# Graph network with attention, gated recurrence, hyperbolic and spectral passes over 4096 nodes

A Trainium2 kernel in raw Bass, and a series of changes to it. Each change is traced through the code, then its result is given.

Each engine runs its own program inside one `nc.Block()`, and counting semaphores are the only order between engines. The sync engine streams the adjacency matrix in `G` = 8 slots, in the first pass waiting on `freed[g]` before each load and raising `loaded[g]` after it. In the first pass the vector engine normalises `x` into `H`, splits the edge values `V` into three bf16 parts in `V19`, and turns each adjacency group into sign masks that alternate between two buffers, `mask_pos[g % 2]` and `mask_neg[g % 2]`. The tensor engine transposes `H`, computes the edge values, and multiplies `V19` by the masks into PSUM banks. The scalar engine copies those banks to `HT`, `V` and `sums`, and later passes reuse the same slots for attention, hyperbolic and spectral products.

## The inputs

The reference program's inputs, by name, type and shape:

~~~text
x: float32 [4096, 128]
adj: float32 [4096, 4096]
L0_gnn_gat_W: float32 [3, 128, 128]
L0_gnn_gat_a: float32 [3, 256, 1]
L0_gnn_edge_Wih: float32 [384, 128]
L0_gnn_edge_Whh: float32 [384, 128]
L0_gnn_edge_bih: float32 [384]
L0_gnn_edge_bhh: float32 [384]
L0_gnn_node_Wih: float32 [384, 128]
L0_gnn_node_Whh: float32 [384, 128]
L0_gnn_node_bih: float32 [384]
L0_gnn_node_bhh: float32 [384]
L1_gnn_weight: float32 [128, 128]
L1_gnn_bias: float32 [128]
L2_gnn_W: float32 [128, 128]
L2_gnn_attn_src: float32 [1, 128]
L2_gnn_attn_dst: float32 [1, 128]
L3_gnn_evals: float32 [4096]
L3_gnn_t: float32 [1]
~~~

## The kernel

This version passes the check below. Parts that the changes do not touch are left out, as marked.

~~~python
from contextlib import ExitStack, nullcontext
import concourse.bass as bass
from concourse import mybir
F32 = mybir.dt.float32
BF16 = mybir.dt.bfloat16
I32 = mybir.dt.int32
ALU = mybir.AluOpType
ACT = mybir.ActivationFunctionType
AX = mybir.AxisListType
P = 128
N = 4096
C = 128
T = N // P
CH = 512
Q = N // CH
B = CH // P
G = T // B
SLOT = B * CH
HALF = N // 2
HEADS = 3
N_LOADS = 18
STEPS = 2 * T
HRING = 5
FAR = 3e38
BIG = 1e30
FAR_UNIT = 2.0 ** 64
STEEP = 2.0 ** 126
NEAR_UNIT = 2.0 ** -64
TINY = 1e-15
MAXNORM = 1.0 - 1e-5
CLIP = 1.0 - 2.0 ** -23
SLOPE = 0.2
LINKS_3, LINKS_5 = 54, 13
NEG0 = 32
VC = 1 + 3 * 2 * HEADS
class Chain:
    def __init__(self, engine, sem):
        self.engine, self.sem, self.at, self.n = engine, sem, 0, 0
    def __call__(self, instruction):
        self.n += 1
        instruction.then_inc(self.sem, 1)
        self.engine.wait_ge(self.sem, self.at + self.n)
    def also(self, instruction):
        self.n += 1
        instruction.then_inc(self.sem, 1)
    def enter(self, i, per):
        self.kept, self.per = self.at + self.n, per
        self.at, self.n = i * per + self.kept, 0
    def leave(self, times):
        assert self.n == self.per, (self.n, self.per)
        self.at, self.n = self.kept + times * self.per, 0
class Count:
    def __init__(self):
        self.at, self.n = 0, 0
    def __call__(self):
        self.n += 1
        return self.at + self.n
    def enter(self, i, per):
        self.kept, self.per = self.at + self.n, per
        self.at, self.n = i * per + self.kept, 0
    def leave(self, times):
        assert self.n == self.per, (self.n, self.per)
        self.at, self.n = self.kept + times * self.per, 0
def s_flat(s, i):
    return s[:, 3 * i:3 * i + 3, :].rearrange("p a t -> p (a t)")
def build(nc, x, adj, adjT, diag, gatW, gatWT, gata, wih, whh, bih, bhh, w1, bias1, w2, att_s, att_d,
          evals, t_in, ident_in, notI_in, sel_in, out):
    PASS_EDGES, PASS_MAX, PASS_HYP, PASS_GATMAX, PASS_SPEC, PASS_BACK = range(6)
    used = [8 * p + 8 * (p > PASS_MAX) for p in range(6)]
    ctx = ExitStack()
    with ctx:
        def sb(name, shape, dt=F32):
            return ctx.enter_context(nc.sbuf_tensor(name, shape, dt))
        def sem(name):
            return ctx.enter_context(nc.semaphore(name))
        banks = [ctx.enter_context(nc.psum_tensor(f"bank{i}", [P, CH], F32)) for i in range(8)]
# ... lines 77 to 93 left out
        X = at(64, T, C)
        R = 80
        H = at(R, T, C)
        HT = at(R + 16, N)
# ... lines 98 to 102 left out
        V, VR = at(R + 90, T, 2 * HEADS), at(R + 91, T, 2 * HEADS)
        V19 = at(R + 92, T, VC, dt=BF16)
        gw = at(R + 104, HEADS * C)
        NM, DEN = at(R + 105.5, 2, T * HEADS), at(R + 106.25, 2, T * HEADS)
# ... lines 107 to 125 left out
        TMP = at(R + 48, T, C)
        ACC = at(R + 64, T, C)
# ... lines 128 to 144 left out
        U = sb("U", [P, 2 * HEADS])
# ... lines 146 to 165 left out
        sup_d = nc.dram_tensor("sup_d", (P, CH + N), F32, kind="Internal").ap()
        hT_d = nc.dram_tensor("hT_d", (P, N), F32, kind="Internal").ap()
        e_d = nc.dram_tensor("e_d", (2 * HEADS, N), F32, kind="Internal").ap()
        nm_d = nc.dram_tensor("nm_d", (HEADS * T, P), F32, kind="Internal").ap()
        mask_d = nc.dram_tensor("mask_d", (STEPS, P, HALF), BF16, kind="Internal").ap()
        gat_d = nc.dram_tensor("gat_d", (3 * T, P), F32, kind="Internal").ap()
        names = """const_loaded edge_rows_ready src_second_broadcast hw_turned hw_turn_copied sums_copied
             first_dst_loaded first_loaded second_broadcast x_added gru_scaled ln_factors
            squares_ready dve_chain signed_chain plain_chain edge_values_scaled blocks_cleared edge_rows_turned
            ln_var ln_sd h_ready tiles_turned turn_copied u_ready v_ready v_copied v19_ready masks_ready diagonal_ready
            support_copied support_stored edge_cols_summed edges_stored flag_ready
            e_broadcast logits_ready logits_used row_max_final den_scaled den_ready nm_turned nm_rows_ready
            nm_stored hw_ready hw_copied probs_ready probs_free heads_ready exponents_ready att_copied
            gates_done gate_r gate_z gate_n_in gate_n gru_out gru_turned mx_done mx_copied norms_ready
            norms_rooted tanh_in tanh_out log_in log_out tangent_ready chunk_evacuated chunk_turned
            chunk_stored acc_used gat_cols_turned gat_rows_ready gat_rows_stored src_broadcast gat_max_done
            dst_loaded den_cleared gat_slope_ready gat_logit_ready gat_exp_ready gat_w_ready gat_w_free even_mask_ready
            even_mask_stored odd_mask_stored den_out den_turned exp_in exp_out ready_to_store out_stored ones_ready hT_stored
            last_exponents_ready depths_ready no_edge_ready sums_cleared
            pool_settled pe_settled act_settled dve_settled""".split()
        S = {n: sem(n) for n in names}
        loaded = [sem(f"tile_loaded{i}") for i in range(G)]
        gat_loaded = [sem(f"gat_loaded{i}") for i in range(G)]
        nm_loaded = [sem(f"nm_loaded{i}") for i in range(2)]
        heads_loaded = [sem(f"heads_loaded{i}") for i in range(HRING)]
        cells_loaded = [sem(f"cells_loaded{i}") for i in range(Q // 2)]
        x_loaded = [sem(f"x_loaded{i}") for i in range(4)]
        freed = [sem(f"tile_freed{i}") for i in range(G)]
        x_v = x.rearrange("(t p) c -> p t c", p=P)
        out_v = out.rearrange("(t p) c -> p t c", p=P)
        natural = adj.rearrange("(r p) j -> p r j", p=P)
        streams = {PASS_EDGES: adjT, PASS_HYP: adjT, PASS_SPEC: adj, PASS_BACK: adjT}
        def diagonal_blocks(slot):
            step = CH + P
            return arena[:, slot * SLOT:slot * SLOT + B * step].rearrange("p (b k) -> p b k", k=step)[:, :, 0:P]
        def settle(engine, name):
            engine.sem_inc(S[name], 1)
        block = ctx.enter_context(nc.Block())
        @block.sync
        def _(sp):
            def load(p, i, g, src):
                sp.wait_ge(freed[g], i + (used[p] + 1))
                sp.dma_start(groups[g], src).then_inc(loaded[g], 16)
            for k in range(4):
                sp.dma_start(X[:, G * k:G * k + G, :], x_v[:, G * k:G * k + G, :]).then_inc(x_loaded[k], 16)
            for dst, src in ((ident[:], ident_in), (gwT, gatWT), (ga[:], gata), (not_i[:], notI_in[:, 7 * P:8 * P])):
                sp.dma_start(dst, src).then_inc(S["first_loaded"], 16)
            for g in range(G):
                sp.sem_inc(freed[g], 1)
            for p in range(6):
                if p == PASS_MAX:
                    v = adjT.rearrange("(t p) i -> p t i", p=P)
                    for half in range(2):
                        with sp.Fori(0, 4) as i:
                            for g in range(G):
                                n = used[p] + half * 8 + g // 4 + 1
                                for slot, dst, src in (
                                        (g % 4, ring[g % 4], natural[:, bass.ds(i * G + g, 1), half * HALF:(half + 1) * HALF]
                                         .rearrange("p r j -> p (r j)")),
                                        (4 + g % 4, groups[4 + g % 4], v[:, B * g:B * g + B, bass.ds(i * CH + half * 4 * CH, CH)])):
                                    sp.wait_ge(freed[slot], i * 2 + n)
                                    sp.dma_start(dst, src).then_inc(loaded[slot], 16)
                    for n in range(STEPS):
                        half, t, slot = n // T, n % T, n % HRING
                        if n < HRING:
                            sp.wait_ge(freed[slot], used[PASS_HYP] + 1)
                        else:
                            sp.wait_ge(S["heads_ready"], HEADS * (n - HRING + 1))
# ... lines 234 to 236 left out
                elif p == PASS_GATMAX:
                    sp.wait_ge(S["even_mask_stored"], 16 * (STEPS // 2))
                    sp.wait_ge(S["odd_mask_stored"], 16 * (STEPS // 2))
                    for n in range(STEPS):
                        sp.wait_ge(freed[n % G], n // G + used[p] + 1)
                        sp.dma_start(not_positive[n % G], mask_d[n]).then_inc(loaded[n % G], 16)
                    for n in range(STEPS):
                        half, t, slot = n // T, n % T, n % G
                        if n < G:
                            sp.wait_ge(freed[slot], used[PASS_SPEC] + 1)
                        else:
                            sp.wait_ge(S["gat_w_ready"], n - G + 1)
                        sp.dma_start(ring[slot], adjT[t * P:(t + 1) * P, half * HALF:(half + 1) * HALF])\
                            .then_inc(gat_loaded[slot], 16)
                elif p in (PASS_SPEC, PASS_BACK):
                    for n in range(STEPS):
# ... lines 253 to 255 left out
                        else:
                            sp.wait_ge(freed[slot], used[p] + n // G + 1)
                        sp.dma_start(ring[slot], streams[p][t * P:(t + 1) * P, half * HALF:(half + 1) * HALF])\
                            .then_inc(loaded[slot], 16)
                else:
                    v = streams[p].rearrange("(t p) i -> p t i", p=P)
# ... lines 262 to 265 left out
        def _(pool):
# ... lines 267 to 276 left out
            for dst, src in loads:
                pool.dma_start(dst, src).then_inc(S["const_loaded"], 16)
            pool.wait_ge(S["turn_copied"], G)
            pool.dma_start(hT_d, HT).then_inc(S["hT_stored"], 16)
            pool.wait_ge(S["edge_rows_ready"], 1)
            for part in range(2):
# ... lines 283 to 287 left out
            def broadcast(first_row, half, place, signal):
                for h in range(HEADS):
                    pool.dma_start(e_bc[:, place * HEADS + h, :],
                                   e_d[first_row + h, half * HALF:(half + 1) * HALF].partition_broadcast(P))\
                        .then_inc(S[signal], 16)
# ... lines 293 to 297 left out
            for half in range(2):
# ... lines 299 to 303 left out
                for q in range(B * half, B * half + B):
                    for g in range(G):
                        if g == q:
                            pool.wait_ge(loaded[4 + q % 4], 16 * (used[PASS_MAX] + 2 * q + q // 4 + 1))
                            d = diagonal_blocks(4 + q % 4)
                            pool.tensor_tensor(d, d, not_i[:].unsqueeze(1).broadcast_to([P, B, P]), ALU.mult)\
# ... lines 310 to 327 left out
            for half in range(2):
                for h in range(HEADS):
                    if half == 0 and h == HEADS - 1:
                        pool.wait_ge(S["hw_turned"], G)
                    if half == 1:
                        pool.wait_ge(freed[5 + h], used[PASS_HYP] + 1)
                    pool.dma_start(nm_bc[half][h], nm_v[h, half * HALF:(half + 1) * HALF].partition_broadcast(P))\
                        .then_inc(nm_loaded[half], 16)
# ... lines 336 to 338 left out
            for i in range(Q // 2):
                pool.dma_start(HT[:, pieces[i]], hT_d[:, pieces[i]]).then_inc(cells_loaded[i], 16)
            pool.wait_ge(S["probs_free"], HEADS * STEPS + 4)
            pool.wait_ge(S["support_stored"], 16 * Q)
# ... lines 343 to 369 left out
        def _(pe):
            pe.wait_ge(S["first_loaded"], 64)
            pe.wait_ge(S["ones_ready"], 1)
            turned = [0]
            def turn(l):
                for k in range(G):
                    pe.wait_ge(S["h_ready"], G * l + k + 1)
                    if turned[0] >= 2:
                        pe.wait_ge(S["turn_copied"], turned[0] - 1)
                    for b in range(B):
                        last = pe.transpose(banks[turned[0] % 2][:, b * P:(b + 1) * P], H[:, B * k + b, :], ident[:])
                    last.then_inc(S["tiles_turned"], 1)
                    turned[0] += 1
                    yield k
# ... lines 384 to 389 left out
                    last = pe.matmul(banks[2 + k % 2][:, b * P:(b + 1) * P], HT[:, t * P:(t + 1) * P], w,
                                     start=True, stop=True)
                last.then_inc(S["mx_done"], 1)
            def turn_chunk(q, u):
                pe.wait_ge(S["chunk_evacuated"], q + (8 * u + 1))
                for b in range(B):
                    last = pe.transpose(banks[1][:, b * P:(b + 1) * P], chunk[:, b * P:(b + 1) * P], ident[:])
                last.then_inc(S["chunk_turned"], 1)
            for h in range(HEADS):
                last = pe.matmul(banks[4][:, 2 * h:2 * h + 2], gwT[:, h * C:(h + 1) * C], ga[:, 2 * h:2 * h + 2],
                                 start=True, stop=True)
            last.then_inc(S["u_ready"], 1)
            pe.wait_ge(S["u_ready"], 2)
            def edge_values(k):
                pe.wait_ge(S["turn_copied"], k + 1)
                if k >= 2:
                    pe.wait_ge(S["v_copied"], k - 1)
                for t in range(B * k, B * k + B):
                    last = pe.matmul(banks[5 + k % 2][:, 6 * t:6 * t + 6], HT[:, t * P:(t + 1) * P], U[:], start=True, stop=True)
                last.then_inc(S["v_ready"], 1)
            def edge_group(q, g):
                plus, minus = banks[(3, 0)[q % 2]], banks[(4, 1)[q % 2]]
                if q == 0:
                    pe.wait_ge(S["v19_ready"], g + 1)
                pe.wait_ge(S["masks_ready"], q * (2 * G) + 2 * (g + 1))
                for b in range(B):
                    t = B * g + b
                    first, end = t == 0, t == T - 1
                    pe.matmul(plus[0:VC, :], V19[:, t, :], mask_pos[g % 2][:, b, :], start=first, stop=end)
                    last = pe.matmul(minus[NEG0:NEG0 + VC, :], V19[:, t, :], mask_neg[g % 2][:, b, :],
                                     start=first, stop=end)
                last.then_inc(freed[g], 1)
            for k in turn(0):
                if k:
                    edge_values(k - 1)
                if k >= 3:
                    edge_group(0, k - 3)
            edge_values(G - 1)
            pe.wait_ge(S["const_loaded"], 16 * N_LOADS)
            def edge_columns(q):
                pe.wait_ge(S["sums_copied"], 2 * q + 2)
                for t in range(B * q, B * q + B):
                    last = pe.matmul(banks[6][:, 8 * t:8 * t + 7], sums[:, t * P:(t + 1) * P], sel[:, 0:7], start=True, stop=True)
                last.then_inc(S["edge_cols_summed"], 1)
            for q in range(Q):
                for g in range(G - 3 if q == 0 else 0, G):
                    edge_group(q, g)
                    if g == 2 and q:
                        edge_columns(q - 1)
            edge_columns(Q - 1)
            for part in range(2):
                pe.wait_ge(S["edge_values_scaled"], part + 1)
                last = pe.transpose(banks[7][0:HEADS * T, part * P:(part + 1) * P], nmf[:, part, :], ident[:])
            last.then_inc(S["edge_rows_turned"], 1)
            pe.sem_inc(S["support_copied"], 1)
            for q in range(Q):
                pe.wait_ge(S["support_copied"], q + 1)
                for g in range(G):
                    pe.wait_ge(loaded[4 + g % 4], 16 * (used[PASS_MAX] + 2 * q + g // 4 + 1))
                    if g == q:
                        pe.wait_ge(S["diagonal_ready"], q + 1)
                    for b in range(B):
                        t = B * g + b
                        last = pe.matmul(banks[2][:], H[:, t, :], groups[4 + g % 4][:, b, :], start=(t == 0), stop=(t == T - 1))
                    last.then_inc(freed[4 + g % 4], 1)
            pe.wait_ge(S["den_ready"], 2)
            pe.transpose(banks[0][0:HEADS * T, 0:P], nmf[:, 2, :], ident[:]).then_inc(S["nm_turned"], 1)
            pe.wait_ge(S["support_copied"], Q + 1)
            def turn_group(k):
                if k >= 2:
                    pe.wait_ge(S["hw_turn_copied"], k - 1)
                for b in range(B):
                    last = pe.transpose(banks[3 + k % 2][:, b * P:(b + 1) * P], H[:, B * k + b, :], ident[:])
                last.then_inc(S["hw_turned"], 1)
            turn_group(0)
            turn_group(1)
            for k in range(G):
                pe.wait_ge(S["hw_turn_copied"], k + 1)
                for t in range(B * k, B * k + B):
                    if t >= 2:
                        pe.wait_ge(S["hw_copied"], t - 1)
                    pe.matmul(banks[1 + t % 2][:, 0:HEADS * C], hT_pair[k % 2][:, (t - B * k) * P:(t - B * k + 1) * P], gw,
                              start=True, stop=True).then_inc(S["hw_ready"], 1)
                if k + 2 < G:
                    turn_group(k + 2)
# ... lines 475 to 482 left out
            def gates(q, cell):
# ... lines 484 to 496 left out
                pe.matmul(bank[2][:], wx[cell][:, 2 * C:], xin, start=True, stop=True)
                pe.matmul(bank[3][:], wh[cell][:, 2 * C:], HT[:, chunk_q], start=True, stop=True).then_inc(S["gates_done"], 1)
            def turn_gru(q):
                pe.wait_ge(S["gru_out"], min(2 * q + 3, 2 * Q))
                for b in range(B):
                    last = pe.transpose(banks[3][:, b * P:(b + 1) * P], so[q % 2][:, b * P:(b + 1) * P], ident[:])
                last.then_inc(S["gru_turned"], 1)
# ... lines 504 to 515 left out
            def turn_normalised(q):
                pe.wait_ge(S["h_ready"], q + (2 * G + 1))
                for b in range(B):
                    last = pe.transpose(banks[5][:, b * P:(b + 1) * P], h4[:, b, :], ident[:])
                last.then_inc(S["tiles_turned"], 1)
            def project_chunk(q):
                pe.wait_ge(S["turn_copied"], q + (2 * G + 1))
                for b in range(B):
                    last = pe.matmul(banks[6][:, b * P:(b + 1) * P], hT4[:, b * P:(b + 1) * P], w2s[:], start=True, stop=True)
                last.then_inc(S["mx_done"], 1)
            def hyperbolic(q, first):
                if not first:
                    pe.wait_ge(S["chunk_evacuated"], q)
                for g in range(G):
# ... lines 530 to 533 left out
                    elif g == 7:
                        project_chunk(q - 1)
                    pe.wait_ge(loaded[g], q * 16 + 16 * (used[PASS_HYP] + 1))
                    for b in range(B):
                        last = pe.matmul(banks[0][:], M1[:, B * g + b, :], groups[g][:, b, :],
                                         start=(g == 0 and b == 0), stop=(g == G - 1 and b == B - 1))
                    last.then_inc(freed[g], 1)
                turn_chunk(q, 0)
            hyperbolic(0, True)
# ... lines 543 to 553 left out
            def turn_quarter(half, b):
                q = B * half + b
                pe.wait_ge(S["chunk_evacuated"], 8 + q + 1)
                if q >= 2:
                    pe.wait_ge(S["chunk_stored"], Q + q - 1)
                for k in range(B):
                    last = pe.transpose(banks[2 + b % 2][:, k * P:(k + 1) * P], out_c[:, b * CH + k * P:b * CH + (k + 1) * P], ident[:])
                last.then_inc(S["chunk_turned"], 1)
            def turn_denominators(half):
                pe.wait_ge(S["den_out"], half + 1)
                if half:
                    pe.wait_ge(S["acc_used"], half)
                for k in range(B):
                    last = pe.transpose(banks[4][:, k * P:(k + 1) * P], den_c[:, k * P:(k + 1) * P], ident[:])
                last.then_inc(S["den_turned"], 1)
# ... lines 569 to 599 left out
            def stream(p, u, stationary):
                for n in range(STEPS):
# ... lines 602 to 608 left out
                    if t == 0 and (u, half) == (3, 1):
                        pe.wait_ge(S["chunk_stored"], 3 * Q)
                    pe.wait_ge(loaded[slot], 16 * (used[p] + n // G + 1))
                    for b in range(B):
                        last = pe.matmul(banks[B * half + b][:], stationary[:, t, :], ring[slot][:, b * CH:(b + 1) * CH],
                                         start=(t == 0), stop=(t == T - 1))
                    last.then_inc(freed[slot], 1)
                    if 3 <= t < 3 + B:
                        if half:
# ... lines 618 to 622 left out
            for b in range(B):
                turn_result(3, 1, b)
        @block.scalar
        def _(act):
            def root(l, q):
                act.wait_ge(S["ln_var"], q + (G * l + 1))
                act.activation(ln[:, 1, :], ln[:, 0, :], ACT.Sqrt).then_inc(S["ln_sd"], 1)
            def turn_copy(l, k):
                act.wait_ge(S["tiles_turned"], G * l + k + 1)
                act.activation(HT[:, k * CH:(k + 1) * CH], banks[(G * l + k) % 2][:], ACT.Copy)\
                    .then_inc(S["turn_copied"], 1)
            def evacuate(q, p, u):
                act.wait_ge(freed[G - 1], q + (used[p] + 2))
                act.activation(chunk, banks[0][:], ACT.Copy).then_inc(S["chunk_evacuated"], 1)
                act.wait_ge(S["chunk_turned"], q + (8 * u + 1))
            def copy_values(k):
                act.wait_ge(S["v_ready"], k + 1)
                act.activation(V[:, B * k:B * k + B, :].rearrange("p t v -> p (t v)"),
                               banks[5 + k % 2][:, 6 * B * k:6 * B * k + 6 * B], ACT.Copy).then_inc(S["v_copied"], 1)
            for q in range(Q):
                root(0, q)
                if q == 0:
                    act.wait_ge(S["u_ready"], 1)
                    act.activation(U[:], banks[4][:, 0:6], ACT.Copy).then_inc(S["u_ready"], 1)
                else:
                    turn_copy(0, q - 1)
                if q >= 2:
                    copy_values(q - 2)
            turn_copy(0, Q - 1)
            copy_values(Q - 2)
            copy_values(Q - 1)
            act.wait_ge(S["sums_cleared"], 1)
            for q in range(Q):
                cols = slice(q * CH, (q + 1) * CH)
                act.wait_ge(freed[G - 1], q + 2)
                act.activation(sums[0:VC, cols], banks[(3, 0)[q % 2]][0:VC, :], ACT.Copy).then_inc(S["sums_copied"], 1)
                act.activation(sums[NEG0:NEG0 + VC, cols], banks[(4, 1)[q % 2]][NEG0:NEG0 + VC, :], ACT.Copy,
                               accum_out=negatives[NEG0:NEG0 + VC, q:q + 1]).then_inc(S["sums_copied"], 1)
            act.wait_ge(S["edge_rows_turned"], 1)
            act.activation(edge_rows, banks[7][0:HEADS * T, 0:2 * P], ACT.Copy).then_inc(S["edge_rows_ready"], 1)
            roots, tanhs, logs = Count(), Count(), Count()
            def row_root(s_, a, b_):
                act.wait_ge(S["norms_ready"], roots())
                act.activation(s_[:, b_, :], s_[:, a, :], ACT.Sqrt).then_inc(S["norms_rooted"], 1)
            def row_tanh(s_, a, b_):
                act.wait_ge(S["tanh_in"], tanhs())
                act.activation(s_[:, b_, :], s_[:, a, :], ACT.Tanh).then_inc(S["tanh_out"], 1)
            def row_log(s_):
                act.wait_ge(S["log_in"], logs())
                act.activation(s_[:, 11, :], s_[:, 11, :], ACT.Ln).then_inc(S["log_out"], 1)
            row_root(s, 13, 13)
            row_tanh(s, 14, 14)
            for part in range(4):
                with act.Fori(0, 2) as i:
                    for g in range(G):
                        if g % 2 == 0:
                            slot = (g + 1) % 4
                            act.wait_ge(loaded[slot], i * 32 + 16 * (used[PASS_MAX] + 4 * part + (g + 1) // 4 + 1))
                            if part in (0, 3):
                                act.wait_ge(S["blocks_cleared"], i * G + (2 * G * (part // 3) + g + 2))
# ... lines 683 to 695 left out
                        if g in (1, 6):
                            with act.If(i) if part == 0 else nullcontext():
                                if g == 1:
                                    act.wait_ge(freed[G - 1], i * 2 + (used[PASS_MAX] + 4 * part + 1))
                                    act.activation(sup_c, banks[2][:], ACT.Copy).then_inc(S["support_copied"], 1)
                                else:
                                    act.wait_ge(S["support_stored"], i * 16 + 2 * part * 16)
                                    settle(act, "act_settled")
            act.wait_ge(freed[G - 1], used[PASS_HYP] + 1)
            act.activation(sup_c, banks[2][:], ACT.Copy).then_inc(S["support_copied"], 1)
            act.wait_ge(S["row_max_final"], 1)
            act.activation(s_flat(s, 0), s_flat(s, 0), ACT.Exp).then_inc(S["den_scaled"], 1)
# ... lines 708 to 712 left out
            act.wait_ge(S["nm_turned"], 1)
            act.activation(rows[:], banks[0][0:HEADS * T, 0:P], ACT.Copy).then_inc(S["nm_rows_ready"], 1)
            for t in range(T):
                act.wait_ge(S["hw_ready"], t + 1)
                act.activation(hW[:, t, :], banks[1 + t % 2][:, 0:HEADS * C], ACT.Copy).then_inc(S["hw_copied"], 1)
            act.wait_ge(S["flag_ready"], 1)
            signed = act.value_load(flag_i[NEG0:NEG0 + 1, 0:1], min_val=0, max_val=1)
            def copy_heads(half):
                act.wait_ge(S["probs_free"], HEADS * T * (half + 1) + 4)
                for b in range(B):
                    last = act.activation(attT[half][:, b * CH:(b + 1) * CH], banks[B * half + b][:], ACT.Copy, scale=1.0 / HEADS)
                last.then_inc(S["att_copied"], 1)
# ... lines 725 to 742 left out
            def scale_chunk(q):
                act.wait_ge(S["gru_turned"], q + 1)
                if q:
                    act.wait_ge(S["x_added"], q)
                for b in range(B):
                    last = act.activation(x_add[:, b * C:(b + 1) * C], banks[3][:, b * C:(b + 1) * C], ACT.Copy,
                                          scale=dg[:, B * q + b:B * q + b + 1])
                last.then_inc(S["gru_scaled"], 1)
            def relu_chunk(q):
                act.wait_ge(S["ln_factors"], q + 1)
                for b in range(B):
                    t = B * q + b
                    last = act.activation(H[:, t, :], X[:, t, :], ACT.Relu, bias=ln[:, 2, b:b + 1], scale=ln[:, 1, b:b + 1])
                last.then_inc(S["h_ready"], 1)
                act.wait_ge(S["h_ready"], G + q + 1)
# ... lines 758 to 791 left out
            def project_copy(k):
                act.wait_ge(S["mx_done"], k + 1)
                act.activation(M1[:, B * k:B * k + B, :].rearrange("p b c -> p (b c)"), banks[2 + k % 2][:], ACT.Copy)\
                    .then_inc(S["mx_copied"], 1)
                act.wait_ge(S["mx_copied"], k + 1)
                row_squares(5, M1, k)
# ... lines 798 to 808 left out
            with act.Fori(0, Q) as q:
                for c, per in ((roots, 2), (tanhs, 2), (logs, 1)):
                    c.enter(q, per)
                evacuate(q, PASS_HYP, 0)
                act.activation(acc4.rearrange("p b c -> p (b c)"), banks[1][:], ACT.Copy).then_inc(S["chunk_stored"], 1)
                row_root(s4, 3, 4)
                row_root(s4, 5, 6)
# ... lines 816 to 819 left out
                act.wait_ge(S["tiles_turned"], q + (2 * G + 1))
                act.activation(hT4, banks[5][:], ACT.Copy).then_inc(S["turn_copied"], 1)
                act.wait_ge(S["mx_done"], q + (G + 1))
                act.activation(M2[:, bass.ds(q * B, B), :].rearrange("p b c -> p (b c)"), banks[6][:], ACT.Copy)\
# ... lines 824 to 826 left out
            act.wait_ge(S["gat_cols_turned"], 2)
            act.activation(rows[0:T, :], banks[2][0:T, 0:P], ACT.Copy).then_inc(S["gat_rows_ready"], 1)
            act.wait_ge(S["gat_cols_turned"], 3)
            act.wait_ge(S["gat_rows_stored"], 16)
            act.activation(rows[0:2 * T, :], banks[2][0:2 * T, 0:P], ACT.Copy).then_inc(S["gat_rows_ready"], 1)
            act.wait_ge(S["first_dst_loaded"], 32)
            def slopes(n):
# ... lines 834 to 840 left out
            def copy_out(half):
                act.wait_ge(S["gat_w_free"], T * (half + 1))
                if half:
                    act.wait_ge(S["chunk_turned"], Q + B)
                for b in range(B):
                    act.activation(out_c[:, b * CH:(b + 1) * CH], banks[((0, 1, 2, 3), (5, 6, 7, 0))[half][b]][:], ACT.Copy)\
                        .then_inc(S["chunk_evacuated"], 1)
# ... lines 848 to 855 left out
            def store_quarter(q):
                act.wait_ge(S["chunk_turned"], q + (8 + 1))
                act.activation(ACC[:, q * B:q * B + B, :].rearrange("p b c -> p (b c)"), banks[2 + q % 2][:], ACT.Copy)\
                    .then_inc(S["chunk_stored"], 1)
            def store_denominators(half):
                act.wait_ge(S["den_turned"], half + 1)
                act.activation(s[:, 6, T // 2 * half:T // 2 * (half + 1)].rearrange("p (b k) -> p b k", b=B),
                               banks[4][:].rearrange("p (k b z) -> p b k z", k=B, b=B)[:, :, :, 0], ACT.Copy).then_inc(S["acc_used"], 1)
            slopes(0)
            slopes(1)
# ... lines 866 to 900 left out
            def copy_result(p, u, half):
                act.wait_ge(freed[G - 1], used[p] + B * (half + 1) + 1)
                act.wait_ge(S["chunk_turned"], 8 * u + B * half)
                for b in range(B):
                    act.activation(out_c[:, b * CH:(b + 1) * CH], banks[B * half + b][:], ACT.Copy)\
                        .then_inc(S["chunk_evacuated"], 1)
            def scale_result(half):
                for q in range(B * half, B * half + B):
                    act.wait_ge(S["chunk_turned"], 8 * 2 + q + 1)
                    for k in range(B):
                        last = act.activation(M1[:, B * q + k, :], banks[B * half + q % 2][:, k * C:(k + 1) * C], ACT.Copy,
                                              scale=s[:, 7, B * q + k:B * q + k + 1])
                    last.then_inc(S["chunk_stored"], 1)
# ... lines 914 to 919 left out
        def _(dve):
# ... lines 921 to 923 left out
            def sc(i):
                return s[:, i, :]
            def ts(o, a, s1, s2, op0, op1=ALU.bypass):
                ch(v.tensor_scalar(o, a, s1, s2, op0, op1) if s2 is not None else v.tensor_scalar(o, a, s1, None, op0))
            def tt(o, a, b_, op):
                ch(v.tensor_tensor(o, a, b_, op))
            def x_tile(q, b):
                return X[:, bass.ds(q * B + b, 1), :].rearrange("p b c -> p (b c)")
            def variances(l, q):
                settle(dve, "dve_settled")
                for b in range(B):
                    (ch if b == B - 1 else ch.also)(v.bn_stats(bn[:, b, :], x_tile(q, b)))
                settle(dve, "dve_settled")
                for b in range(B):
                    (ch if b == B - 1 else ch.also)(v.bn_aggr(mv[:, b, :], bn[:, b, :]))
                v.tensor_scalar(ln[:, 0, :], mv[:, :, 1], 1e-5, None, ALU.add).then_inc(S["ln_var"], 1)
            def factors(l, q, last=True):
                r, nb = ln[:, 1, :], ln[:, 2, :]
                dve.wait_ge(S["ln_sd"], q + (G * l + 1))
# ... lines 943 to 947 left out
                ch(v.scalar_tensor_tensor(r, ln[:, 3, :], 1.5, r, ALU.add, ALU.mult))
                final = v.scalar_tensor_tensor(nb, mv[:, :, 0], -1.0, r, ALU.mult, ALU.mult)
                if last:
                    final.then_inc(S["ln_factors"], 1)
                    dve.wait_ge(S["ln_factors"], q + (1 if l == 1 else Q + 1))
                else:
                    ch(final)
            def normalise(l, q, h_of):
                r, nb = ln[:, 1, :], ln[:, 2, :]
                factors(l, q, last=False)
                for b in range(B):
                    (ch if b == B - 1 else ch.also)(v.tensor_scalar(h_of[:, b, :], x_tile(q, b), r[:, b:b + 1], nb[:, b:b + 1],
                                                                    ALU.mult, ALU.add))
                v.tensor_scalar(h_of, h_of, 0.0, None, ALU.max).then_inc(S["h_ready"], 1)
                dve.wait_ge(S["h_ready"], q + (G * l + 1))
            ch(v.memset(V19, 1.0))
            v.memset(sums, 0.0).then_inc(S["sums_cleared"], 1)
            def split_values(k):
                dve.wait_ge(S["v_copied"], k + 1)
                tiles = slice(B * k, B * k + B)
                for part in range(3):
                    src = V[:, tiles, :] if part == 0 else VR[:, tiles, :]
                    dst = V19[:, tiles, 1 + 6 * part:7 + 6 * part]
                    if part < 2:
                        ch(v.tensor_copy(dst, src))
                        tt(VR[:, tiles, :], src, dst, ALU.subtract)
                    else:
                        v.tensor_copy(dst, src).then_inc(S["v19_ready"], 1)
            def edge_masks(q, g):
                dve.wait_ge(loaded[g], q * 16 + 16)
                if q == g:
                    d = diagonal_blocks(g)
                    ch(v.tensor_tensor(d, d, not_i[:].unsqueeze(1).broadcast_to([P, B, P]), ALU.mult))
                if g >= 2:
                    dve.wait_ge(freed[g - 2], q + 2)
                elif q:
                    dve.wait_ge(freed[g + 6], q + 1)
                v.tensor_scalar(mask_pos[g % 2], groups[g], 0.0, None, ALU.is_gt).then_inc(S["masks_ready"], 1)
                v.tensor_scalar(mask_neg[g % 2], groups[g], 0.0, None, ALU.is_lt)\
                    .then_inc(S["masks_ready"], 1)
            for q in range(Q):
                if q % 2 == 0:
                    dve.wait_ge(x_loaded[q // 2], 16)
                variances(0, q)
                if q == 2:
                    dve.wait_ge(S["first_loaded"], 64)
                if q >= 2:
                    edge_masks(0, q - 2)
                normalise(0, q, H[:, B * q:B * q + B, :])
                if q >= 2:
                    split_values(q - 2)
            split_values(Q - 2)
            edge_masks(0, Q - 2)
            split_values(Q - 1)
            edge_masks(0, Q - 1)
            for q in range(1, Q):
                for g in range(G):
                    edge_masks(q, g)
            dve.wait_ge(S["const_loaded"], 16 * N_LOADS)
            dve.wait_ge(freed[G - 1], Q + 1)
            dve.wait_ge(S["edge_cols_summed"], Q)
            linear = banks[6][:, 0:8 * T].rearrange("p (t k) -> p t k", k=8)[:, :, 0:7]
            ch(v.tensor_copy(ecol[:, :, 0:7], linear))
            ch(v.scalar_tensor_tensor(ecol[:, :, 0:7], ecol[:, :, 0:7], SLOPE, linear, ALU.mult, ALU.max))
            edge_values = nmf[:].rearrange("p a (h t) -> p a t h", h=HEADS)
            v.tensor_scalar(edge_values[:, 0], ecol[:, :, 0:HEADS], -NEAR_UNIT, None, ALU.mult).then_inc(S["edge_values_scaled"], 1)
            tt(ecol[:, :, 4:7], ecol[:, :, 4:7], ecol[:, :, 0:HEADS], ALU.subtract)
            v.tensor_scalar(edge_values[:, 1], ecol[:, :, 4:7], -NEAR_UNIT, None, ALU.mult).then_inc(S["edge_values_scaled"], 1)
            at_count = slice(NEG0, NEG0 + 1)
            dve.wait_ge(S["sums_copied"], 2 * Q)
            ch(v.tensor_reduce(flag[at_count, :], negatives[at_count, :], AX.X, ALU.max))
            ts(flag[at_count, :], flag[at_count, :], 1.0, None, ALU.min)
            v.tensor_copy(flag_i[at_count, :], flag[at_count, :]).then_inc(S["flag_ready"], 1)
# ... lines 1021 to 1023 left out
            def rooted(ins):
                ins.then_inc(S["norms_ready"], 1)
                dve.wait_ge(S["norms_rooted"], roots())
            def tanhed(ins):
                ins.then_inc(S["tanh_in"], 1)
                dve.wait_ge(S["tanh_out"], tanhs())
# ... lines 1030 to 1047 left out
            def over(s_, o, a, b_):
                ch(v.reciprocal(s_[:, 12, :], s_[:, b_, :]))
                tt(s_[:, o, :], s_[:, a, :], s_[:, 12, :], ALU.mult)
# ... lines 1051 to 1064 left out
            def maxima_part(part, link, signed):
# ... lines 1066 to 1069 left out
                elif part % 2 == 0:
                    dve.wait_ge(S["second_broadcast" if half else "e_broadcast"], 16 * HEADS)
                with dve.Fori(0, 2) as i:
                    link.enter(i, (G // 2 + G + 2 * G * HEADS if signed else G // 2) + 1)
                    for g in range(G):
                        half_rows = ring[g % 4]
                        for k in (g, g + 1) if g % 2 == 0 else ():
                            dve.wait_ge(loaded[k % 4], i * 32 + 16 * (used[PASS_MAX] + 4 * part + k // 4 + 1))
                            if on_diagonal:
                                settle(dve, "dve_settled")
                                d = ring_all[:, bass.ds(i * (G * P) + (k % 4 * SLOT + k * P), P)]
                                v.tensor_tensor(d, d, not_i[:], ALU.mult).then_inc(S["blocks_cleared"], 1)
                        if on_diagonal:
                            dve.wait_ge(S["blocks_cleared"], i * G + (2 * G * half + g + 1))
# ... lines 1084 to 1130 left out
            v.tensor_tensor(f1.rearrange("p (h t) -> p h t", h=HEADS), by_head[:, 0], NM[:, 1, :].rearrange(rt, h=HEADS),
                            ALU.subtract).then_inc(S["row_max_final"], 1)
            dve.wait_ge(S["den_scaled"], 2)
            tt(f0.rearrange("p (h t) -> p h t", h=HEADS), f0.rearrange("p (h t) -> p h t", h=HEADS),
# ... lines 1135 to 1138 left out
            dve.wait_ge(S["den_scaled"], 3)
            v.tensor_tensor(nmf[:, 2, :], nmf[:, 0, :], nmf[:, 1, :], ALU.subtract).then_inc(S["den_ready"], 1)
            dve.wait_ge(S["logits_used"], 2 * T * HEADS + 3)
            for k in range(G):
# ... lines 1143 to 1219 left out
            def squares(o, a, tmp):
                tt(tmp, a, a, ALU.mult)
                rooted(v.tensor_reduce(o, tmp, AX.X, ALU.add))
# ... lines 1223 to 1262 left out
            for g in range(G):
                tiles = slice(B * g, B * g + B)
                def factor(i):
                    return sc(i)[:, tiles].unsqueeze(2).broadcast_to([P, B, C])
                ch.also(v.tensor_tensor(M1[:, tiles, :], M1[:, tiles, :], factor(14), ALU.mult))
                tt(TMP[:, tiles, :], avec[:, 3, :].unsqueeze(1).broadcast_to([P, B, C]), factor(15), ALU.mult)
                v.tensor_tensor(M1[:, tiles, :], M1[:, tiles, :], TMP[:, tiles, :], ALU.add).then_inc(S["tangent_ready"], 1)
            dve.wait_ge(S["tangent_ready"], G)
            def c4(i):
                return s4[:, i, :]
            def wide4(col):
                return col.unsqueeze(2).broadcast_to([P, B, C])
# ... lines 1275 to 1338 left out
            def scores(n):
                half, t, buf = n // T, n % T, gat_p[n % 4]
                if n == T:
                    dve.wait_ge(S["dst_loaded"], 32)
                dve.wait_ge(S["gat_slope_ready"], n + 1)
                v.scalar_tensor_tensor(buf, dst_all[0][:, half * HALF:(half + 1) * HALF], s[:, 0, t:t + 1], buf,
                                       ALU.add, ALU.max).then_inc(S["gat_logit_ready"], 1)
# ... lines 1346 to 1381 left out
def kernel(**inputs):
# ... lines 1383 to 1387 left out
    def cols(a, n):
        return np.ascontiguousarray(a.reshape(n, P).T)
    def row(a):
        return np.ascontiguousarray(np.broadcast_to(a.reshape(1, C), (P, C)))
# ... lines 1392 to 1417 left out
    aps = [nc.dram_tensor(f"in_{k}", a.shape, mybir.dt.from_np(a.dtype), kind="ExternalInput").ap() for k, a in arrays.items()]
    out = nc.dram_tensor("out_x", (N, C), F32, kind="ExternalOutput").ap()
# ... lines 1420 to 1423 left out
~~~

## The check

Each version is built for the chip and then run in the instruction-level simulator with its race detector on. The run must end, and the outputs must be finite and agree with the reference within bounds. A version can fail by a data race (a PSUM bank conflict among them), a semaphore race, a deadlock, NaN or inf, wrong values, a read of memory that it has not written, or a refusal by the build. The simulator fills memory that was never written with NaN and refuses most reads of bytes that still belong to an earlier tile.

## Change 1, to the kernel above

~~~diff
--- before.py
+++ after.py
@@ -432,8 +432,16 @@
                     last = pe.matmul(banks[6][:, 8 * t:8 * t + 7], sums[:, t * P:(t + 1) * P], sel[:, 0:7], start=True, stop=True)
                 last.then_inc(S["edge_cols_summed"], 1)
             for q in range(Q):
-                for g in range(G - 3 if q == 0 else 0, G):
-                    edge_group(q, g)
+                plus, minus = banks[(3, 0)[q % 2]], banks[(4, 1)[q % 2]]
+                for g in range(G):
+                    pe.wait_ge(S["masks_ready"], q * (2 * G) + 2 * (g + 1))
+                    for b in range(B):
+                        t = B * g + b
+                        first, end = t == 0, t == T - 1
+                        pe.matmul(plus[0:VC, :], V19[:, t, :], mask_pos[g % 2][:, b, :], start=first, stop=end)
+                        last = pe.matmul(minus[NEG0:NEG0 + VC, :], V19[:, t, :], mask_neg[g % 2][:, b, :],
+                                         start=first, stop=end)
+                    last.then_inc(freed[g], 1)
                     if g == 2 and q:
                         edge_columns(q - 1)
             edge_columns(Q - 1)
~~~

The change replaces the `edge_group` calls in the tensor engine's main `q` loop by an inline body that runs every `g` from 0 for each `q` and waits on `masks_ready` alone. Two things are to be checked: whether each group of `q == 0` is accumulated, and `freed[g]` raised for it, exactly once, and whether every tile of `V19` is written before a matmul reads it.

The loop `for k in turn(0):` is kept, and its `edge_group(0, k - 3)` covers groups 0 to 4 of `q == 0` for k = 3 to 7, taking `freed[0]` to `freed[4]` from 1 to 2. The new loop starts at `g` = 0 again, so these five groups are accumulated twice and raise `freed` twice. The repeated group 0 waits for `masks_ready` at 2, a count long passed, and reads `mask_pos[0]`. On the vector engine `edge_masks(0, 6)` writes `mask_pos[0]` as soon as `dve.wait_ge(freed[g - 2], q + 2)` sees `freed[4]` at 2. That value comes from the first pass over group 4, which the tensor engine issues before the repeated read. No line holds the write back until that read has ended.

`V19` has a second fault. Group 5 now waits only for `masks_ready` at 12, and the vector engine issues `edge_masks(0, 5)` before `split_values(5)`, so tiles 20 to 23 may not yet hold their split values. The tensor engine reaches the repeated group 0 before group 5, so the unordered access to the mask buffer is met first.

Verdict: it fails with a data race.

Result: the version failed with a data race.

~~~text
RaceCondition: Single-core race (core 0)
WRITE(arena) without proper synchronization with prior op READ(arena) which is PE instruction #108, but this WRITE is only synchronized with PE instructions through #103.
Prior Instruction I-1555 :  PE Matmult wait:S[masks_ready]>=2 out=[dt.float32@bank3_set:[[512, 19], [1, 512]]] in=[dt.bfloat16@arena_set+57344:[[96768, 128], [1, 512]], dt.bfloat16@arena_set+88064:[[96768, 128], [1, 19]]] start_tensor_calc=True stop_tensor_calc=False tile_size=(128, 32) tile_position=(0, 0) 
[cut]
~~~

## Change 2, to the kernel above

~~~diff
--- before.py
+++ after.py
@@ -402,29 +402,14 @@
             pe.wait_ge(S["u_ready"], 2)
             def edge_values(k):
                 pe.wait_ge(S["turn_copied"], k + 1)
-                if k >= 2:
-                    pe.wait_ge(S["v_copied"], k - 1)
                 for t in range(B * k, B * k + B):
-                    last = pe.matmul(banks[5 + k % 2][:, 6 * t:6 * t + 6], HT[:, t * P:(t + 1) * P], U[:], start=True, stop=True)
+                    last = pe.matmul(banks[5][:, 6 * t:6 * t + 6], HT[:, t * P:(t + 1) * P], U[:], start=True, stop=True)
                 last.then_inc(S["v_ready"], 1)
-            def edge_group(q, g):
-                plus, minus = banks[(3, 0)[q % 2]], banks[(4, 1)[q % 2]]
-                if q == 0:
-                    pe.wait_ge(S["v19_ready"], g + 1)
-                pe.wait_ge(S["masks_ready"], q * (2 * G) + 2 * (g + 1))
-                for b in range(B):
-                    t = B * g + b
-                    first, end = t == 0, t == T - 1
-                    pe.matmul(plus[0:VC, :], V19[:, t, :], mask_pos[g % 2][:, b, :], start=first, stop=end)
-                    last = pe.matmul(minus[NEG0:NEG0 + VC, :], V19[:, t, :], mask_neg[g % 2][:, b, :],
-                                     start=first, stop=end)
-                last.then_inc(freed[g], 1)
             for k in turn(0):
                 if k:
                     edge_values(k - 1)
-                if k >= 3:
-                    edge_group(0, k - 3)
             edge_values(G - 1)
+            pe.wait_ge(S["v19_ready"], 1)
             pe.wait_ge(S["const_loaded"], 16 * N_LOADS)
             def edge_columns(q):
                 pe.wait_ge(S["sums_copied"], 2 * q + 2)
@@ -432,8 +417,16 @@
                     last = pe.matmul(banks[6][:, 8 * t:8 * t + 7], sums[:, t * P:(t + 1) * P], sel[:, 0:7], start=True, stop=True)
                 last.then_inc(S["edge_cols_summed"], 1)
             for q in range(Q):
-                for g in range(G - 3 if q == 0 else 0, G):
-                    edge_group(q, g)
+                plus, minus = banks[(3, 0)[q % 2]], banks[(4, 1)[q % 2]]
+                for g in range(G):
+                    pe.wait_ge(S["masks_ready"], q * (2 * G) + 2 * (g + 1))
+                    for b in range(B):
+                        t = B * g + b
+                        first, end = t == 0, t == T - 1
+                        pe.matmul(plus[0:VC, :], V19[:, t, :], mask_pos[g % 2][:, b, :], start=first, stop=end)
+                        last = pe.matmul(minus[NEG0:NEG0 + VC, :], V19[:, t, :], mask_neg[g % 2][:, b, :],
+                                         start=first, stop=end)
+                    last.then_inc(freed[g], 1)
                     if g == 2 and q:
                         edge_columns(q - 1)
             edge_columns(Q - 1)
@@ -635,10 +628,6 @@
                 act.wait_ge(freed[G - 1], q + (used[p] + 2))
                 act.activation(chunk, banks[0][:], ACT.Copy).then_inc(S["chunk_evacuated"], 1)
                 act.wait_ge(S["chunk_turned"], q + (8 * u + 1))
-            def copy_values(k):
-                act.wait_ge(S["v_ready"], k + 1)
-                act.activation(V[:, B * k:B * k + B, :].rearrange("p t v -> p (t v)"),
-                               banks[5 + k % 2][:, 6 * B * k:6 * B * k + 6 * B], ACT.Copy).then_inc(S["v_copied"], 1)
             for q in range(Q):
                 root(0, q)
                 if q == 0:
@@ -646,11 +635,9 @@
                     act.activation(U[:], banks[4][:, 0:6], ACT.Copy).then_inc(S["u_ready"], 1)
                 else:
                     turn_copy(0, q - 1)
-                if q >= 2:
-                    copy_values(q - 2)
             turn_copy(0, Q - 1)
-            copy_values(Q - 2)
-            copy_values(Q - 1)
+            act.wait_ge(S["v_ready"], G)
+            act.activation(V.rearrange("p t v -> p (t v)"), banks[5][:, 0:6 * T], ACT.Copy).then_inc(S["v_copied"], 1)
             act.wait_ge(S["sums_cleared"], 1)
             for q in range(Q):
                 cols = slice(q * CH, (q + 1) * CH)
@@ -989,20 +976,32 @@
                 if q % 2 == 0:
                     dve.wait_ge(x_loaded[q // 2], 16)
                 variances(0, q)
-                if q == 2:
-                    dve.wait_ge(S["first_loaded"], 64)
-                if q >= 2:
-                    edge_masks(0, q - 2)
                 normalise(0, q, H[:, B * q:B * q + B, :])
-                if q >= 2:
-                    split_values(q - 2)
-            split_values(Q - 2)
-            edge_masks(0, Q - 2)
-            split_values(Q - 1)
-            edge_masks(0, Q - 1)
-            for q in range(1, Q):
+            ch(v.memset(V19, 1.0))
+            v.memset(sums, 0.0).then_inc(S["sums_cleared"], 1)
+            dve.wait_ge(S["v_copied"], 1)
+            for part in range(3):
+                src = V if part == 0 else VR
+                dst = V19[:, :, 1 + 6 * part:7 + 6 * part]
+                if part < 2:
+                    ch(v.tensor_copy(dst, src))
+                    tt(VR, src, dst, ALU.subtract)
+                else:
+                    v.tensor_copy(dst, src).then_inc(S["v19_ready"], 1)
+            dve.wait_ge(S["first_loaded"], 64)
+            for q in range(Q):
                 for g in range(G):
-                    edge_masks(q, g)
+                    dve.wait_ge(loaded[g], q * 16 + 16)
+                    if q == g:
+                        d = diagonal_blocks(g)
+                        ch(v.tensor_tensor(d, d, not_i[:].unsqueeze(1).broadcast_to([P, B, P]), ALU.mult))
+                    if g >= 2:
+                        dve.wait_ge(freed[g - 2], q + 2)
+                    else:
+                        dve.wait_ge(freed[g + 6], q + 1)
+                    v.tensor_scalar(mask_pos[g % 2], groups[g], 0.0, None, ALU.is_gt).then_inc(S["masks_ready"], 1)
+                    v.tensor_scalar(mask_neg[g % 2], groups[g], 0.0, None, ALU.is_lt)\
+                        .then_inc(S["masks_ready"], 1)
             dve.wait_ge(S["const_loaded"], 16 * N_LOADS)
             dve.wait_ge(freed[G - 1], Q + 1)
             dve.wait_ge(S["edge_cols_summed"], Q)
~~~

The change gathers all edge values in `banks[5]`, copies them to `V` at once, fills `V19` in one piece, and runs every edge group after the `turn(0)` loop. Two things are to be checked: whether `banks[5]` holds all `T` tiles' values intact when the copy runs, and whether the later memset of `sums` ends before the scalar engine writes `sums`, with `sums_cleared` raised twice.

`edge_values(k)` writes columns `6 * t:6 * t + 6` for four tiles, so eight calls fill columns 0 to 191 of the bank's 512, none twice. Each matmul has `start=True`, which by the Trainium skill's page "PSUM — Partial Sum Buffer" clears status bits over the bank and leaves its data. The one copy stands behind `act.wait_ge(S["v_ready"], G)`. The eighth increment sits on the last matmul of `edge_values(7)`, and matmuls complete in program order, so all 32 tiles are in place. No reader of the bank comes earlier, so no `v_copied` wait is needed.

The early memset already meets the `sums_cleared` wait of 1. The first write to `sums` also waits at `act.wait_ge(freed[G - 1], q + 2)` for `freed[7]` = 2. The initial raise gives 1; the other is group 7's, behind `masks_ready` at 16. The vector engine issues those masks after the later memset, with the five instructions of the `part` loop between. Its queue is strict FIFO. `ch` waits for four of the five to complete, so the memset, issued before them, has ended by then.

Verdict: it passes the check.

Result: the version passed the check.

## Change 3, on top of change 2

~~~diff
--- before.py
+++ after.py
@@ -947,31 +947,6 @@
                                                                     ALU.mult, ALU.add))
                 v.tensor_scalar(h_of, h_of, 0.0, None, ALU.max).then_inc(S["h_ready"], 1)
                 dve.wait_ge(S["h_ready"], q + (G * l + 1))
-            ch(v.memset(V19, 1.0))
-            v.memset(sums, 0.0).then_inc(S["sums_cleared"], 1)
-            def split_values(k):
-                dve.wait_ge(S["v_copied"], k + 1)
-                tiles = slice(B * k, B * k + B)
-                for part in range(3):
-                    src = V[:, tiles, :] if part == 0 else VR[:, tiles, :]
-                    dst = V19[:, tiles, 1 + 6 * part:7 + 6 * part]
-                    if part < 2:
-                        ch(v.tensor_copy(dst, src))
-                        tt(VR[:, tiles, :], src, dst, ALU.subtract)
-                    else:
-                        v.tensor_copy(dst, src).then_inc(S["v19_ready"], 1)
-            def edge_masks(q, g):
-                dve.wait_ge(loaded[g], q * 16 + 16)
-                if q == g:
-                    d = diagonal_blocks(g)
-                    ch(v.tensor_tensor(d, d, not_i[:].unsqueeze(1).broadcast_to([P, B, P]), ALU.mult))
-                if g >= 2:
-                    dve.wait_ge(freed[g - 2], q + 2)
-                elif q:
-                    dve.wait_ge(freed[g + 6], q + 1)
-                v.tensor_scalar(mask_pos[g % 2], groups[g], 0.0, None, ALU.is_gt).then_inc(S["masks_ready"], 1)
-                v.tensor_scalar(mask_neg[g % 2], groups[g], 0.0, None, ALU.is_lt)\
-                    .then_inc(S["masks_ready"], 1)
             for q in range(Q):
                 if q % 2 == 0:
                     dve.wait_ge(x_loaded[q // 2], 16)
~~~

The change deletes the vector engine's early memsets of `V19` and `sums` and its functions `split_values` and `edge_masks`. Two things are to be checked: whether the remaining memsets meet the scalar engine's `sums_cleared` wait and precede every other write to `V19` and `sums`, and whether no remaining line calls a deleted function or counts on the deleted semaphore increments.

What remains is `ch(v.memset(V19, 1.0))` and `v.memset(sums, 0.0).then_inc(S["sums_cleared"], 1)` after the last `normalise`. `sums_cleared` reaches 1, and the scalar engine waits for 1 before its first copy into `sums`, so that wait now orders the two directly. The memset needs `root(0, q)` only up to q = 7, and the scalar engine issues all eight before that wait, so no circle forms. `ch` waits for the `V19` memset to complete. Only then does the `part` loop write columns 1 to 18, and column 0 keeps its 1.0.

In the version it starts from, `V19` is filled by `for part in range(3):` and the masks are built inside the `q` and `g` loops, so neither deleted function has a caller. `v19_ready` gets one increment against `pe.wait_ge(S["v19_ready"], 1)`. `masks_ready` gets 8 × 8 × 2 = 128, and the highest wait is 7 × 16 + 16 = 128. The deleted `ch` call removes one chain increment, and `Chain` computes every wait from `self.at + self.n`, which falls by the same one.

Verdict: it passes the check.

Result: the version passed the check.
